# A change to a kernel

A Trainium2 kernel in raw Bass. Each change is traced through the code before it is run; then its result is given, and at the end why.

## The inputs

From the reference program:

~~~python
kernel_name = 'mk_xattn_ffn_d4_seqx_r8_e6ba6d'
~~~

The reference program's inputs, by name, type and shape:

~~~text
x: float32 [4, 256, 128]
ctx_1024: float32 [4, 512, 128]
mask_BxS2_bk0: bool [4, 512]
mask_1x1xSxS2_bk0: bool [1, 1, 256, 512]
mask_BxS2_bf1: bool [4, 512]
L0_xattn_g1: float32 [128]
L0_xattn_b1: float32 [128]
L0_xattn_g2: float32 [128]
L0_xattn_b2: float32 [128]
L0_xattn_Wq: float32 [128, 1024]
L0_xattn_Wkv: float32 [128, 2048]
L0_xattn_Wout: float32 [1024, 128]
L0_ffn_Wg: float32 [128, 8]
L0_ffn_Ws1: float32 [128, 256]
L0_ffn_Ws3: float32 [128, 256]
L0_ffn_Ws2: float32 [256, 128]
L0_ffn_We1: float32 [8, 128, 256]
L0_ffn_We3: float32 [8, 128, 256]
L0_ffn_We2: float32 [8, 256, 128]
L1_xattn_Wq: float32 [128, 128]
L1_xattn_Wk: float32 [128, 128]
L1_xattn_Wv: float32 [128, 128]
L1_xattn_Wo: float32 [128, 128]
L1_xattn_bo: float32 [128]
L1_ffn_routing_W: float32 [8, 128]
L1_ffn_expert_bias: float32 [8]
L1_ffn_sW1: float32 [128, 64]
L1_ffn_sb1: float32 [64]
L1_ffn_sW2: float32 [64, 128]
L1_ffn_sb2: float32 [128]
L1_ffn_rW1: float32 [8, 128, 64]
L1_ffn_rb1: float32 [8, 64]
L1_ffn_rW2: float32 [8, 64, 128]
L1_ffn_rb2: float32 [8, 128]
L2_xattn_Wq: float32 [128, 128]
L2_ffn_W1: float32 [8, 128, 512]
L2_ffn_b1: float32 [8, 512]
L2_ffn_W2: float32 [8, 512, 128]
L2_ffn_b2: float32 [8, 128]
L2_ffn_gate_W: float32 [128, 8]
L2_ffn_shared_W: float32 [128, 128]
L2_ffn_shared_b: float32 [128]
L2_ffn_gamma: float32 [128]
L2_ffn_beta: float32 [128]
L3_xattn_Wq: float32 [128, 128]
L3_xattn_bq: float32 [128]
L3_xattn_Wk: float32 [128, 128]
L3_xattn_bk: float32 [128]
L3_xattn_Wv: float32 [128, 128]
L3_xattn_bv: float32 [128]
L3_xattn_Wo: float32 [128, 128]
L3_xattn_bo: float32 [128]
L3_ffn_gate_w: float32 [128, 4]
L3_ffn_gate_b: float32 [4]
L3_ffn_sw1: float32 [2, 128, 512]
L3_ffn_sb1: float32 [2, 512]
L3_ffn_sw2: float32 [2, 512, 128]
L3_ffn_sb2: float32 [2, 128]
L3_ffn_rw1: float32 [4, 128, 512]
L3_ffn_rb1: float32 [4, 512]
L3_ffn_rw2: float32 [4, 512, 128]
L3_ffn_rb2: float32 [4, 128]
~~~

## The kernel

This version passes the check below. Parts that the changes do not touch are left out, as marked.

~~~python
from contextlib import ExitStack
import concourse.bass as bass
from concourse import mybir
ALU = mybir.AluOpType
ACT = mybir.ActivationFunctionType
F32 = mybir.dt.float32
F32R = mybir.dt.float32r
U8 = mybir.dt.uint8
AX_X = mybir.AxisListType.X
AX_XY = mybir.AxisListType.XY
P = 128
D = 128
EPS = 1e-5
FAR = 1e30
NEVER = 3.0e38
HEADS = 16
MOE = {
# ... lines 18 to 24 left out
def build(nc, a, out):
    B, S, _ = a["x"].shape
    S2 = a["ctx_1024"].shape[1]
    NT, CT = S // P, S2 // P
    KV0 = S2 + S
    HALF = HEADS // 2
    ATT = {
# ... lines 32 to 35 left out
    with ExitStack() as ctx:
        def sb(name, shape, dt=F32):
            return ctx.enter_context(nc.sbuf_tensor(name, shape, dt))
        wq0 = sb("wq0", [P, 1024])
        wkv0 = sb("wkv0", [P, 2048])
        wo0 = sb("wo0", [P, HALF, D])
        wqkv = {t: sb("wqkv_" + t, [P, 3, D]) for t in ("a1", "a3")}
        wo_pad = {t: sb("wo_pad_" + t, [P, 4, D]) for t in ("a1", "a3")}
        wq2 = sb("wq2", [P, D])
        w_up = {"f1": sb("up_f1", [P, 10, 64])}
        w_dn = {"f1": sb("dn_f1", [P, 10, D])}
        big = sb("big", [P, 2 * 8 * 512])
        w_up["f0"] = big[:, 0:9 * 512].rearrange("p (e j f) -> p e j f", e=9, j=2)
        w_dn["f0"] = big[:, 9 * 512:9 * 768].rearrange("p (e c o) -> p e c o", e=9, c=2)
        w_up["f2"] = w_up["f3"] = big_up = big[:, 0:4096].rearrange("p (e f) -> p e f", e=8)
        w_dn["f2"] = w_dn["f3"] = big_dn = big[:, 4096:8192].rearrange("p (e c o) -> p e c o", e=8, c=4)
        w_shared2 = sb("w_shared2", [P, D])
        w_gate = {t: sb("gate_" + t, [P, MOE[t]["routed"]]) for t in MOE}
        b_gate = {"f1": sb("bgate_f1", [P, 8]), "f3": sb("bgate_f3", [P, 4])}
        b_up = {"f1": sb("bup_f1", [P, 5]), "f2": sb("bup_f2", [P, 32]), "f3": sb("bup_f3", [P, 24])}
        b_dn = {"f1": sb("bdn_f1", [9, D]), "f2": sb("bdn_f2", [8, D]), "f3": sb("bdn_f3", [6, D])}
        gb0 = sb("gb0", [P, 4])
        split = sb("split", [P, 2])
        lane8 = sb("lane8", [P, 4])
        bqk3 = sb("bqk3", [P, 2, 4])
# ... lines 61 to 66 stand in the diff
        neg_half = sb("neg_half", [P, 6])
        pos_half = sb("pos_half", [P, 2, 8])
        bias1 = sb("bias1", [P, NT, S2])
        bias2 = sb("bias2", [P, NT, S])
        mask1_u8 = sb("mask1_u8", [P, NT, S2], U8)
        tok = sb("tok", [P, 2, CT + NT, D])
        X = tok[:, :, CT:CT + NT, :]
        nrm = sb("nrm", [P, CT + NT, D])
        stats = sb("stats", [P, CT + NT, 6])
        mv = sb("mv", [P, CT + NT, 2])
        var_eps = sb("var_eps", [P, CT + NT])
        rstd = sb("rstd", [P, CT + NT])
        ctxT = sb("ctxT", [P, 2, S2])
        kvT = sb("kvT", [P, KV0])
        xnT = sb("xnT", [P, 2, S])
        mask_u8 = sb("mask_u8", [P, 2, 2, S2], U8)
        bias0 = sb("bias0", [P, KV0])
# ... lines 84 to 91 left out
        vals = sb("vals", [P, 6, 1024])
# ... lines 93 to 111 left out
        acc = o_raw[:, 0, :].rearrange("p (k d) -> p k d", d=D)
        gl = sb("gl", [P, 2, NT, D])
# ... lines 114 to 117 left out
        ps = ctx.enter_context(nc.psum_tensor("ps", [P, 8, 512], F32))
        def sem(name):
            return ctx.enter_context(nc.semaphore(name))
        w_early, w_rest, w_out = sem("w_early"), sem("w_rest"), sem("w_out")
# ... lines 122 to 130 stand in the diff
                                                "turned", "pt_dve", "y")]
                if t != "a2":
                    names += [t + "_" + n for n in ("pt_act", "av", "o_raw", "linv", "r", "oT",
                                                    "qm_act")]
            else:
                names += [t + "_" + n for n in ("logits", "logit", "r_act", "comb", "up", "act", "down", "y_used")]
                names += ["f0_h"] if t == "f0" else [t + "_" + n for n in ("combT", "combT_sb", "b2", "r_mid")]
        names += ["f1_r_pool", "f2_sh", "f2_gl", "f2_e_stats", "f2_e_rstd"]
        s = {n: sem(n) for n in names}
        nums = sorted(x.num for x in s.values())
        assert nums == list(range(nums[0], nums[0] + len(nums)))
        block = ctx.enter_context(nc.Block())
        def unit(t, u):
            c, rest = divmod(u, NT * ATT[t]["hpc"])
            qt, j = divmod(rest, ATT[t]["hpc"])
# ... lines 146 to 154 left out
        def before(t, r, name):
            once = {"stats": NT, "rstd": 1, "normed": NT, "xT": NT, "xnT": 1, "x_done": NT}[name]
            more = {"stats": CT + NT, "rstd": 1, "normed": CT + NT, "xT": CT, "xnT": 1}.get(name, 0)
            return once * nth(t, r) + more * min(nth(t, r), 2)
# ... lines 159 to 183 left out
        def proj_out(t, j):
            if t == "a0":
# ... lines 186 to 189 left out
                return vals[:, k, 512 * half:512 * half + 512], ps[:, j % 6, :]
# ... lines 191 to 194 left out
        def expert_groups(t):
            e, n = MOE[t]["routed"], MOE[t]["shared"]
            if t == "f1":
# ... lines 198 to 200 left out
            return sum(len(x) for x in groups[:g])
        def down_before(t, u):
            return first_of(expert_groups(t), (u - 8) // MOE[t]["chunks"] + 1)
        def iteration_end(eng, me):
            eng.drain().then_inc(s["ended"], 1)
            eng.wait_ge(go[me], 1)
            eng.sem_clear(go[me])
        n_early, n_rest = [0], [0]
        N_LOAD, N_BIG0, N_BIG = 16 * 10, 16 * 13, 16 * 4
# ... lines 210 to 274 stand in the diff
                for r in range(2):
                    one = bass.ds(2 * i + r, 1)
                    load(tok[:, r, 0:CT, :], a["ctx_1024"][one].rearrange("o (t p) d -> p (o t) d", p=P))
                    load(X[:, r], a["x"][one].rearrange("o (t p) d -> p (o t) d", p=P))
                    load(mask_u8[:, r, 0, :], a["mask0"][one, :].broadcast_to([P, S2]))
                    load(mask_u8[:, r, 1, :], a["mask3"][one, :].broadcast_to([P, S2]))
                    load(ctxT[:, r, :], a["ctxT"][one].rearrange("o d s -> d (o s)"))
                def load_big(which, dst, src):
                    sp.dma_start(dst, src).then_inc(s[which], 16)
                load_big("big0_loaded", w_up["f0"][:, 8, 0, :], a["L0_ffn_Ws1"])
                load_big("big0_loaded", w_up["f0"][:, 8, 1, :], a["L0_ffn_Ws3"])
                load_big("big0_loaded", w_dn["f0"][:, 8], a["L0_ffn_Ws2"].rearrange("(c p) o -> p c o", p=P))
                load_big("big0_loaded", w_up["f0"][:, 0:8, 0, :], a["L0_ffn_We1"].rearrange("e d f -> d e f"))
                load_big("big0_loaded", w_up["f0"][:, 0:8, 1, :], a["L0_ffn_We3"].rearrange("e d f -> d e f"))
                for e in range(8):
                    load_big("big0_loaded", w_dn["f0"][:, e], a["L0_ffn_We2"][e].rearrange("(c p) o -> p c o", p=P))
                sp.wait_ge(s["x_done"], before("f0", 1, "x_done") + NT)
                for e in range(0, 8, 4):
                    load_big("big2_loaded", big_up[:, e:e + 4, :], a["L2_ffn_W1"][e:e + 4].rearrange("e d f -> d e f"))
                    load_big("big2_loaded", big_dn[:, e:e + 4], a["L2_ffn_W2"][e:e + 4].rearrange("e (c p) o -> p e c o", p=P))
                sp.wait_ge(s["x_done"], before("f2", 1, "x_done") + NT)
                load_big("big3_loaded", big_up[:, 0:4, :], a["L3_ffn_rw1"].rearrange("e d f -> d e f"))
                load_big("big3_loaded", big_up[:, 4:6, :], a["L3_ffn_sw1"].rearrange("e d f -> d e f"))
                load_big("big3_loaded", big_dn[:, 0:4], a["L3_ffn_rw2"].rearrange("e (c p) o -> p e c o", p=P))
                load_big("big3_loaded", big_dn[:, 4:6], a["L3_ffn_sw2"].rearrange("e (c p) o -> p e c o", p=P))
                for r in range(2):
                    sp.wait_ge(s["x_done"], before("f3", r, "x_done") + NT)
                    sp.dma_start(out[bass.ds(2 * i + r, 1)].rearrange("o (t p) d -> p (o t) d", p=P), X[:, r]) \
                        .then_inc(s["stored"], 16)
                sp.wait_ge(s["stored"], 32)
                sp.wait_ge(s["ended"], 4)
                sp.sem_clear(range(nums[0], nums[-1] + 1))
                for e in go:
# ... lines 308 to 328 stand in the diff
            for c0, n, w in ((0, 2, 64), (2, HEADS, 8)):
# ... lines 330 to 336 stand in the diff
                                        channel_multiplier=-1).then_inc(consts_ready, 1)
            with pool.Fori(0, B // 2):
                def root(mean_var, tmp, dst, signal):
                    nc.gpsimd.tensor_scalar(tmp, mean_var[:, :, 1], EPS, None, ALU.add).then_inc(s["pool_step"], 1)
                    n_pool[0] += 1
                    pool.wait_ge(s["pool_step"], n_pool[0])
                    nc.gpsimd.tensor_tensor(dst, tmp, neg_half[:, 0:tmp.shape[1]], ALU.pow).then_inc(signal, 1)
                n_pool = [0]
                def ready_next(t, r):
                    n = before(t, r, "stats")
                    if t == "a0":
                        pool.wait_ge(s["stats"], n + CT + NT)
                        root(mv[:], var_eps[:], rstd[:], s["rstd"])
                        n += CT + NT
                    pool.wait_ge(s["stats"], n + NT)
                    root(mv[:, CT:CT + NT, :], var_eps[:, CT:CT + NT], rstd[:, CT:CT + NT], s["rstd"])
                    if t == "f1":
                        pool.wait_ge(s["f1_r_mid"], since(t, r, "r_mid") + 1)
                        nc.gpsimd.tensor_tensor(rt[3][:], rt[2][:], pos_half[:], ALU.pow).then_inc(s["f1_r_pool"], 1)
                ready_next(*RUNS[0])
                for n, (t, r) in enumerate(RUNS):
                    if (t, r) == ("f0", 0):
                        pool.wait_ge(s["x_done"], before(t, r, "x_done"))
                        nc.gpsimd.memset(vals_pad, 0.0).then_inc(s["vals_zeroed"], 1)
                    if n + 1 < len(RUNS):
                        ready_next(*RUNS[n + 1])
                    if t == "f2":
                        pool.wait_ge(s["f2_e_stats"], since(t, r, "e_stats") * NT + NT)
                        root(end_mv[:], end_var[:], end_rstd[:], s["f2_e_rstd"])
                iteration_end(pool, "pool")
        @block.tensor
# ... lines 368 to 380 stand in the diff
                    for k in range(CT):
                        pe.wait_ge(s["normed"], ready + k + 1)
                        tr(ps[:, 7, P * k:P * k + P], nrm[:, k, :], ident[:]).then_inc(s["xT"], 1)
                    ready += CT + NT
                    pe.wait_ge(s["xnT"], seen + 1)
                for k in range(NT):
                    pe.wait_ge(s["normed"], ready + k + 1)
                    tr(ps[:, 7, P * k:P * k + P], nrm[:, CT + k, :], ident[:]).then_inc(s["xT"], 1)
            def route(t, r):
                if t[0] == "a":
                    return
                pe.wait_ge(s["xnT"], before(t, r, "xnT") + 1)
                for k in range(NT):
                    m = mm(ps[:, 7, 8 * k:8 * k + MOE[t]["routed"]], xnT[:, r, P * k:P * k + P], w_gate[t][:],
                           start=True, stop=True)
                if t == "f2":
                    for k in range(NT):
                        m = mm(ps[:, 7, S + P * k:S + P * k + P], xnT[:, r, P * k:P * k + P], w_shared2[:],
                               start=True, stop=True)
                m.then_inc(s[t + "_logits"], 1)
            def projections(t, r):
                for j, (n, lhsT, rhs) in enumerate(proj_jobs(t, r)):
# ... lines 403 to 406 left out
                    mm(ps[:, j % 6, 0:n], lhsT, rhs, start=True, stop=True).then_inc(s[t + "_proj"], 1)
            def stacked_projections(t, r):
                for g in range(4):
                    if g == 2:
                        pe.wait_ge(s["x_done"], before(t, r, "x_done"))
# ... lines 412 to 420 left out
            def q_projection(t, r):
                if nth(t, r):
                    pe.wait_ge(s["x_done"], before(t, r, "x_done"))
# ... lines 424 to 428 left out
            def attention(t, r, after):
# ... lines 430 to 469 left out
                def av(g):
# ... lines 471 to 473 left out
                    if g == 0:
                        if t == "a0":
                            pe.wait_ge(s[t + "_qm"], since(t, r, "qm") + HEADS // 2)
                            pe.wait_ge(s[t + "_qm_act"], since(t, r, "qm_act") + HEADS // 2)
# ... lines 478 to 503 left out
                wo = wo0 if t == "a0" else wo_pad[t]
# ... lines 505 to 510 left out
            def attention2(r, after):
                t = "a2"
                pe.wait_ge(s["x_done"], before(t, r, "x_done"))
                mm(ps[:, 0, 0:S], wq2[:], ctxT[:, r, 0:S], start=True, stop=True).then_inc(s[t + "_proj"], 1)
# ... lines 515 to 517 left out
                mm(ps[:, 6, 0:S], wq2[:], xnT[:, r, :], start=True, stop=True).then_inc(s[t + "_qproj"], 1)
# ... lines 519 to 537 left out
            def mixture(t, r, after):
                cfg = MOE[t]
                ne, nch = cfg["routed"] + cfg["shared"], cfg["chunks"]
                if t == "f2":
                    pe.wait_ge(s["big2_loaded"], N_BIG)
                if t == "f3":
                    pe.wait_ge(s["big3_loaded"], N_BIG)
                groups = expert_groups(t)
                units = [(g, c) for g in range(len(groups)) for c in range(nch)]
                def up(u):
                    g, c = units[u]
                    if u >= 4:
                        pe.wait_ge(s[t + ("_h" if t == "f0" else "_act")], since(t, r, "up") + u - 3)
# ... lines 551 to 561 left out
                def down(g):
                    pe.wait_ge(s[t + ("_h" if t == "f0" else "_act")], since(t, r, "up") + nch * (g + 1))
                    for i, e in enumerate(groups[g]):
# ... lines 565 to 567 left out
                        elif r == 1 and t == "f0":
                            pe.wait_ge(s["x_done"], before(t, r, "x_done"))
# ... lines 570 to 578 left out
                def biases():
                    pe.wait_ge(s["x_done"], before(t, r, "x_done"))
                    pe.wait_ge(s[t + "_comb"], since(t, r, "comb") + 1)
                    for k in range(NT):
                        m = tr(ps[0:ne, 6, P * k:P * k + P], comb[:, r, k, 0:ne], ident[:])
                    m.then_inc(s[t + "_combT"], 1)
                    pe.wait_ge(s[t + "_combT_sb"], since(t, r, "combT_sb") + 1)
                    for k in range(NT):
                        m = mm(ps[:, 6, P * k:P * k + P], combT[0:ne, P * k:P * k + P], b_dn[t][:], start=True, stop=True)
# ... lines 588 to 590 left out
                for g in range(len(groups)):
                    for u in range(nch * (g + 1), min(nch * (g + 2), len(units))):
                        up(u)
                    down(g)
                    if g == 1 and t != "f0":
# ... lines 596 to 601 stand in the diff
                turn_x(*RUNS[0])
                for n, (t, r) in enumerate(RUNS):
                    after = RUNS[n + 1] if n + 1 < len(RUNS) else None
                    if n and RUNS[n - 1][0][0] == "f" and t[0] == "a":
                        pe.wait_ge(s["x_done"], before(t, r, "x_done"))
                    if t == "f0":
                        pe.wait_ge(s["big0_loaded"], N_BIG0)
                        pe.wait_ge(w_rest, n_rest[0])
                    if t[0] == "f":
                        mixture(t, r, after)
                        continue
                    pe.wait_ge(s["xnT"], before(t, r, "xnT") + (2 if t == "a0" else 1))
                    if t == "a2":
                        attention2(r, after)
                        continue
                    if t == "a0":
                        projections(t, r)
                        q_projection(t, r)
                    else:
                        stacked_projections(t, r)
                    attention(t, r, after)
                iteration_end(pe, "pe")
# ... lines 624 to 629 stand in the diff
                U = HEADS * NT
                def exps(u):
                    act.wait_ge(s[t + "_biased"], since(t, r, "biased") + u + 1)
                    p = prob[:, u % 4, 0:nk]
# ... lines 634 to 649 left out
                for i in range(U + 7):
# ... lines 651 to 660 left out
                    if after and i == (U + 4 if after[0] == "f1" else 27):
                        ready_router(*after)
            def stacked(t, g, keys):
                j = 1 if keys else 0
                dst, src = (kst if keys else qst)[:, g, :], stack_out(g, keys)
                if t == "a3":
                    ins = f(dst, src, ACT.Identity, bias=bqk3_split[:, j, g:g + 1], scale=split[:, j:j + 1])
                else:
                    ins = f(dst, src, ACT.Copy, scale=split[:, j:j + 1])
                ins.then_inc(s[t + "_ev_act"], 1)
            def stacked_queries(t, r, h):
                act.wait_ge(s[t + "_ev_dve"], since(t, r, "ev_dve") + 2 * (h // 4) + 2)
                f(qst_m[:, h, :], qst[:, h // 4, :], ACT.Copy, scale=lane8[:, h % 4:h % 4 + 1]) \
                    .then_inc(s[t + "_qm_act"], 1)
            def ready_tokens(t, r):
                n = before(t, r, "xT")
                if t == "a0":
                    act.wait_ge(w_early, n_early[0])
                    act.wait_ge(s["xT"], n + CT + NT)
                    if r == 1:
                        act.wait_ge(s["a0_qproj"], HALF)
                    f(kvT[:, S2:KV0], ps[:, 7, 0:S], ACT.Identity, bias=gb0[:, 3:4], scale=gb0[:, 2:3]) \
                        .then_inc(s["xnT"], 1)
                    return
                act.wait_ge(s["xT"], n + NT)
                nc.scalar.copy(xnT[:, r, :], ps[:, 7, 0:S]).then_inc(s["xnT"], 1)
            def ready_router(t, r):
                if t == "f0":
                    act.wait_ge(s[t + "_logit"], since(t, r, "logit") + 1)
                    f(rt[1][:], logit[:], ACT.Exp, scale=-1.0).then_inc(s[t + "_r_act"], 1)
                elif t == "f1":
# ... lines 692 to 700 left out
                if t == "f2":
                    act.wait_ge(s["f2_sh"], since("f2", r, "sh") + 1)
                    f(gl[:, r], gl[:, r], ACT.Gelu).then_inc(s["f2_gl"], 1)
            def mixture(t, r, after):
                groups, nch = expert_groups(t), MOE[t]["chunks"]
                for u in range(len(groups) * nch):
# ... lines 707 to 720 left out
                    col = e // 2 if t == "f1" else e * nch + c
                    f(h, ps[:, u % 4, 0:S], {"f1": ACT.Silu, "f2": ACT.Gelu, "f3": ACT.Relu}[t],
                      bias=b_up[t][:, col:col + 1]).then_inc(s[t + "_act"], 1)
                if after and t == "f1":
                    ready_router(*after)
            with act.Fori(0, B // 2):
                ready_tokens(*RUNS[0])
                for n, (t, r) in enumerate(RUNS):
# ... lines 729 to 732 left out
                    if t == "a2":
                        act.wait_ge(s[t + "_proj"], since(t, r, "proj") + 1 + NT)
                        nc.scalar.copy(vals[:, 2, 0:S], ps[:, 1, 0:S]).then_inc(s[t + "_ev_act"], 1)
                    elif t == "a0":
                        nj = len(proj_jobs(t))
                        for j in range(1, nj, 2):
                            act.wait_ge(s[t + "_proj"], since(t, r, "proj") + j + 1)
                            dst, src = proj_out(t, j)
                            nc.scalar.copy(dst, src).then_inc(s[t + "_ev_act"], 1)
# ... lines 742 to 757 left out
                    else:
# ... lines 759 to 763 left out
                        if t == "a1":
                            act.wait_ge(s["vals_zeroed"], 1)
                        act.wait_ge(s[t + "_proj"], since(t, r, "proj") + 9)
                        nc.scalar.copy(vals_pad[:, :, :, 0:8], ps[:, 4, :].rearrange("p (k h i) -> p k h i", k=CT, i=8)) \
                            .then_inc(s[t + "_ev_act"], 1)
                        attention(t, r, after)
                iteration_end(act, "act")
# ... lines 771 to 792 stand in the diff
                ins.then_inc(s["dve_step"], 1)
                dve.wait_ge(s["dve_step"], step[0])
            def spread(src, lo, hi):
                for k in range(lo, hi):
                    ins = v.bn_stats(stats[:, k, :], src[:, k, :])
                link(ins)
                for k in range(lo, hi):
                    v.bn_aggr(mv[:, k, :], stats[:, k, :]).then_inc(s["stats"], 1)
            def normed(src, lo, hi, n_rstd):
                dve.wait_ge(s["rstd"], n_rstd)
                for k in range(lo, hi):
                    v.tensor_scalar(nrm[:, k, :], src[:, k, :], mv[:, k, 0:1], rstd[:, k:k + 1], ALU.subtract, ALU.mult) \
                        .then_inc(s["normed"], 1)
            def ready_spread(t, r):
                if nth(t, r) >= 2:
                    dve.wait_ge(s["x_done"], NT * (nth(t, r) - 1))
                dve.wait_ge(s["xT"], before(t, r, "xT"))
# ... lines 810 to 813 left out
            def ready_normed(t, r):
                n, m = before(t, r, "rstd"), before(t, r, "normed")
                if t != "a0":
                    normed(tok[:, r], CT, CT + NT, n + 1)
                    return
                normed(tok[:, r], 0, CT + NT, n + 1)
                dve.wait_ge(s["normed"], m + CT + NT)
                spread(nrm, CT, CT + NT)
                normed(nrm, CT, CT + NT, n + 2)
            def ready_context(t, r):
                if t != "a0":
                    return
                dve.wait_ge(s["xT"], before(t, r, "xT") + CT)
                if r == 1:
                    dve.wait_ge(s["a0_qproj"], HALF)
                v.tensor_scalar(kvT[:, 0:S2], ps[:, 7, 0:S2], gb0[:, 0:1], gb0[:, 1:2], ALU.mult, ALU.add) \
                    .then_inc(s["xnT"], 1)
            def attention(t, r, after):
                nk, hpc, rows, scale = (ATT[t][x] for x in ("nk", "hpc", "rows", "scale"))
                half = nk // P // 2
                U = HEADS * NT
                def add_bias(u):
# ... lines 836 to 840 left out
                    bias = {"a0": bias0[:], "a1": bias1[:, unit(t, u)[1], :], "a3": bias3[:]}[t]
# ... lines 842 to 852 left out
                def inverse(c):
# ... lines 854 to 858 left out
                    for qt in range(NT):
                        ins = v.tensor_copy(linv_wide[:, c % 2, qt, :].rearrange("p (h r) -> p h r", h=hpc),
                                            linv[:, hs, qt:qt + 1].broadcast_to([P, hpc, rows]))
                    ins.then_inc(s[t + "_linv"], 1)
                def scale_out(c):
                    dve.wait_ge(s[t + "_r"], since(t, r, "r") + c + 1)
                    dve.wait_ge(s[t + "_o_raw"], since(t, r, "o_raw") + c + 1)
                    v.tensor_tensor(oT[:, c, :], o_raw[:, c % 2, :], ps[:, 6, S:2 * S], ALU.mult).then_inc(s[t + "_oT"], 1)
                w = NT * hpc
                for i in range(U + 8):
# ... lines 869 to 883 left out
                        ready_logits(*after)
                    if after and i == 30 and after[0] != "f1":
                        ready_weights(*after)
                    if 3 <= i < U + 3:
# ... lines 888 to 894 stand in the diff
                        .then_inc(s["x_done"], 1)
                if after and after[0] == "f1":
                    ready_weights(*after)
            def stacked(t, r, g, keys):
                j = 1 if keys else 0
                dst, src = (kst if keys else qst)[:, g, :], stack_out(g, keys)
                dve.wait_ge(s[t + "_ev_act"], since(t, r, "ev_act") + 2 * g + 2 - j)
                if t == "a3":
                    ins = v.scalar_tensor_tensor(out=dst, in0=src, scalar=bqk3[:, j, g:g + 1], in1=dst, op0=ALU.add,
                                                 op1=ALU.add)
                else:
                    ins = v.tensor_tensor(dst, src, dst, ALU.add)
                ins.then_inc(s[t + "_ev_dve"], 1)
# ... lines 908 to 911 left out
            def attention2(r, after):
# ... lines 913 to 932 left out
                for qt in range(NT):
                    dve.wait_ge(s[t + "_y"], since(t, r, "y") + NT)
                    v.scalar_tensor_tensor(out=X[:, r, qt, :], in0=ps[:, 6, P * qt:P * qt + P], scalar=linv[:, 0, qt:qt + 1],
                                           in1=X[:, r, qt, :], op0=ALU.mult, op1=ALU.add).then_inc(s["x_done"], 1)
                ready_weights(*after)
            def ready_logits(t, r):
                if t[0] == "a":
                    return
                E = MOE[t]["routed"]
# ... lines 942 to 947 left out
                if t in b_gate:
                    for k in range(NT):
                        ins = v.tensor_tensor(logit[:, k, 0:E], b_gate[t][:], lg[:, k, :], ALU.add)
                else:
                    ins = v.tensor_copy(logit[:, :, 0:E], lg)
                ins.then_inc(s[t + "_logit"], 1)
                if t == "f2":
                    for k in range(NT):
                        ins = v.tensor_tensor(gl[:, r, k, :], sb2[:, 0, :], ps[:, 7, S + P * k:S + P * k + P], ALU.add)
                    ins.then_inc(s["f2_sh"], 1)
                dve.wait_ge(s[t + "_logit"], since(t, r, "logit") + 1)
                for k in range(NT):
                    ins = v.max(top8[:, k, :], logit[:, k, :])
                link(ins)
                if t in ("f2", "f3"):
                    for k in range(NT):
                        ins = v.tensor_scalar(rt[1][:, k, :], logit[:, k, :], top8[:, k, 0:1], None, ALU.subtract)
                    ins.then_inc(s[t + "_r_mid"], 1)
                link(v.memset(top8[:, :, 2:8], NEVER))
                for k in range(NT):
                    ins = v.match_replace(cut[:, k, :], top8[:, k, :], logit[:, k, :], -NEVER)
                link(ins)
                link(v.tensor_tensor(rt[0][:], cut[:], logit[:], ALU.not_equal))
            def ready_weights(t, r):
                if t[0] == "a":
                    return
                E = MOE[t]["routed"]
# ... lines 975 to 978 left out
                elif t == "f1":
                    dve.wait_ge(s[t + "_r_act"], since(t, r, "r_act") + 3)
                    v.scalar_tensor_tensor(out=rt[2][:], in0=logit[:], scalar=0.0, in1=rt[1][:], op0=ALU.max,
                                           op1=ALU.add).then_inc(s[t + "_r_mid"], 1)
                    dve.wait_ge(s["f1_r_pool"], since("f1", r, "r_pool") + 1)
                else:
                    dve.wait_ge(s[t + "_r_act"], since(t, r, "r_act") + 1)
                if t == "f1":
                    v.tensor_tensor(comb[:, r, :, 0:E], rt[3][:, :, 0:E], rt[0][:, :, 0:E], ALU.mult).then_inc(s[t + "_comb"], 1)
                else:
                    link(v.tensor_tensor(rt[4][:], rt[3][:], rt[0][:], ALU.mult))
                    link(v.tensor_reduce(rsum[:], (rt[3] if t == "f3" else rt[4])[:], AX_X, ALU.add))
                    link(v.reciprocal(rinv[:], rsum[:]))
                    for k in range(NT):
                        ins = v.tensor_scalar(comb[:, r, k, 0:E], rt[4][:, k, 0:E], rinv[:, k:k + 1],
# ... lines 994 to 999 stand in the diff
                total = acc if t == "f2" else X[:, r]
                if t == "f2":
                    dve.wait_ge(s["f2_gl"], since("f2", r, "gl") + 1)
                    link(v.tensor_scalar(acc, gl[:, r], 0.5, None, ALU.mult))
                def hidden(u):
# ... lines 1005 to 1007 left out
                    v.tensor_tensor(hT[:, u % 8 // 2, u % 2, :], act_tmp[:, u % 4, :], ps[:, u % 4, S:2 * S], ALU.mult) \
                        .then_inc(s[t + "_h"], 1)
                def add_expert(n, e):
                    dve.wait_ge(s[t + "_down"], since(t, r, "down") + n + 1)
                    for k in range(NT):
# ... lines 1013 to 1015 left out
                        v.scalar_tensor_tensor(out=total[:, k, :], in0=ps[:, 4 + n % 2, P * k:P * k + P],
                                               scalar=comb[:, r, k, e:e + 1], in1=total[:, k, :], op0=ALU.mult,
                                               op1=ALU.add).then_inc(s["x_done" if last else t + "_y_used"], 1)
# ... lines 1019 to 1021 left out
                if t == "f0":
                    for u in range(nch):
                        hidden(u)
                for g in range(len(groups)):
                    if t == "f0":
                        for u in range(nch * (g + 1), min(nch * (g + 2), nch * len(groups))):
                            hidden(u)
                    for i, e in enumerate(groups[g]):
                        add_expert(first_of(groups, g) + i, e)
                    if g == 0 and after:
                        ready_spread(*after)
                    if g == 1 and after:
# ... lines 1034 to 1039 stand in the diff
                        ready_weights(*after)
                if t == "f0":
                    return
                dve.wait_ge(s[t + "_b2"], since(t, r, "b2") + 1)
                dve.wait_ge(s[t + "_y_used"], since(t, r, "y_used") + NT * ne)
                for k in range(NT):
                    ins = v.tensor_tensor(total[:, k, :], total[:, k, :], ps[:, 6, P * k:P * k + P], ALU.add)
                    if t == "f2":
                        link(ins)
                    else:
                        ins.then_inc(s["x_done"], 1)
                if t == "f2":
                    for k in range(NT):
                        ins = v.bn_stats(end_stats[:, k, :], acc[:, k, :])
# ... lines 1054 to 1056 left out
                    dve.wait_ge(s["f2_e_rstd"], since("f2", r, "e_rstd") + 1)
                    for k in range(NT):
                        ins = v.tensor_scalar(acc[:, k, :], acc[:, k, :], end_mv[:, k, 0:1], end_rstd[:, k:k + 1],
                                              ALU.subtract, ALU.mult)
                    for j, op in ((1, ALU.mult), (2, ALU.add)):
                        link(ins)
                        for k in range(NT):
                            ins = v.tensor_tensor(acc[:, k, :], acc[:, k, :], sb2[:, j, :], op)
                    link(ins)
                    for k in range(NT):
                        v.tensor_tensor(X[:, r, k, :], X[:, r, k, :], acc[:, k, :], ALU.add).then_inc(s["x_done"], 1)
            with dve.Fori(0, B // 2):
                step[0] = 0
                dve.wait_ge(s["loaded"], N_LOAD)
                ready_spread(*RUNS[0])
                ready_normed(*RUNS[0])
                ready_context(*RUNS[0])
                for n, (t, r) in enumerate(RUNS):
                    after = RUNS[n + 1] if n + 1 < len(RUNS) else None
                    dve.wait_ge(s["x_done"], before(t, r, "x_done"))
                    if t == "f0":
                        dve.wait_ge(w_rest, n_rest[0])
                    if t[0] == "f":
                        mixture(t, r, after)
                        continue
                    if t == "a2":
                        attention2(r, after)
                        continue
                    if t != "a1":
                        v.tensor_scalar(bias0[:, 0:S2], mask_u8[:, r, 0 if t == "a0" else 1, :], -1.0, FAR, ALU.add, ALU.mult)
                    for j in range(0, len(proj_jobs(t)), 2):
                        dve.wait_ge(s[t + "_proj"], since(t, r, "proj") + j + 1)
                        dst, src = proj_out(t, j)
                        v.tensor_copy(dst, src).then_inc(s[t + "_ev_dve"], 1)
                    if t == "a0":
                        for c in range(0, HALF, 2):
                            dve.wait_ge(s[t + "_qproj"], since(t, r, "qproj") + c + 1)
                            for j in range(2):
                                v.tensor_scalar(qm[:, 2 * c + j, :], ps[:, 6, 0:S], rowmask[:, j:j + 1], None, ALU.mult) \
# ... lines 1096 to 1132 left out
~~~

## The check

Each version is built for the chip and then run in the instruction-level simulator with its race detector on. The run must end, and the outputs must be finite and agree with the reference within bounds. A version can fail by a data race, a semaphore race, a deadlock, NaN or inf, wrong values, a read of memory that it has not written, or a refusal by the build. The simulator fills memory that was never written with NaN and refuses most reads of bytes that still belong to an earlier tile.

## Change 1, to the kernel above

~~~diff
--- before.py
+++ after.py
@@ -61,6 +61,7 @@
         bqk3_split = sb("bqk3_split", [P, 2, 4])
         bv_pad = sb("bv_pad", [P, 4])
         bo = {"a1": sb("bo_a1", [P, D]), "a3": sb("bo_a3", [P, D])}
+        bo3_all = sb("bo3_all", [P, D])
         sb2 = sb("sb2", [P, 3, D])
         ident = sb("ident", [P, P])
         rowmask = sb("rowmask", [P, 2 + HEADS])
@@ -122,9 +123,8 @@
         masks = sem("masks")
         zeroed = sem("zeroed")
         consts_ready = sem("consts_ready")
-        setup_dve, setup_pe = sem("setup_dve"), sem("setup_pe")
         go = {e: sem("go_" + e) for e in ("pe", "act", "dve", "pool")}
-        names = ["stats", "rstd", "normed", "xT", "xnT", "x_done", "loaded", "vals_zeroed", "big0_loaded", "big2_loaded", "big3_loaded", "dve_step", "pool_step", "stored", "ended"]
+        names = ["bv_wide", "bv_out", "bo3", "stats", "rstd", "normed", "xT", "xnT", "x_done", "loaded", "vals_zeroed", "big0_loaded", "big2_loaded", "big3_loaded", "dve_step", "pool_step", "stored", "ended"]
         for t in PHASES:
             if t[0] == "a":
                 names += [t + "_" + n for n in ("proj", "ev_dve", "ev_act", "qproj", "qm", "scores", "biased", "exped",
@@ -210,65 +210,6 @@
         N_CONSTS = 1 + NT + 2
         @block.sync
         def _(sp):
-            def early(dst, src):
-                sp.dma_start(dst, src).then_inc(w_early, 16)
-                n_early[0] += 16
-            def rest(dst, src):
-                sp.dma_start(dst, src).then_inc(w_rest, 16)
-                n_rest[0] += 16
-            def col(name):
-                return a[name].rearrange("(p o) -> p o", o=1)
-            for j, n in enumerate(("g1", "b1", "g2", "b2")):
-                early(gb0[:, j:j + 1], col("L0_xattn_" + n))
-            early(wkv0[:], a["L0_xattn_Wkv"])
-            early(wq0[:], a["L0_xattn_Wq"])
-            early(wo0[:], a["L0_xattn_Wout"].rearrange("(c p) o -> p c o", p=P))
-            early(mask1_u8[:], a["mask1"].rearrange("(t p) k -> p t k", p=P))
-            for t, l in (("a1", "L1"), ("a3", "L3")):
-                early(bo[t][:], a[f"{l}_xattn_bo"].rearrange("(o d) -> o d", o=1).broadcast_to([P, D]))
-            sp.wait_ge(zeroed, 5)
-            for t, l in (("a1", "L1"), ("a3", "L3")):
-                wo = a[f"{l}_xattn_WoT"].rearrange("(c j i) o -> j i c o", c=4, j=4)
-                for j in range(4):
-                    early(wo_pad[t][32 * j:32 * j + 8], wo[j])
-            bv = a["L3_xattn_bv"].rearrange("(c j i) -> j i c", c=4, j=4)
-            with nc.allow_non_contiguous_dma(reason="128 biases into columns"):
-                for j in range(4):
-                    early(bv_pad[32 * j:32 * j + 8, :], bv[j])
-            rest(w_gate["f0"][:], a["L0_ffn_Wg"])
-            for t, l in (("a1", "L1"), ("a3", "L3")):
-                for j, n in enumerate("qkv"):
-                    rest(wqkv[t][:, j, :], a[f"{l}_xattn_W{n}T"])
-            with nc.allow_non_contiguous_dma(reason="128 biases into columns"):
-                for j, n in enumerate(("bq", "bk")):
-                    for k in range(4):
-                        early(bqk3[32 * k:32 * k + 32, j, :], a["L3_xattn_" + n].rearrange("(g r) -> r g", r=32))
-            rest(w_gate["f1"][:], a["L1_ffn_routing_WT"])
-            rest(b_gate["f1"][:], a["L1_ffn_expert_bias"].rearrange("(o d) -> o d", o=1).broadcast_to([P, 8]))
-            rest(w_up["f1"][:, 0:8, :], a["L1_ffn_rW1"].rearrange("e d f -> d e f"))
-            rest(w_up["f1"][:, 8, :], a["L1_ffn_sW1"])
-            rest(b_dn["f1"][0:8, :], a["L1_ffn_rb2"])
-            rest(b_dn["f1"][8:9, :], a["L1_ffn_sb2"].rearrange("(o d) -> o d", o=1))
-            rest(wq2[:], a["L2_xattn_WqT"])
-            rest(w_gate["f2"][:], a["L2_ffn_gate_W"])
-            rest(w_shared2[:], a["L2_ffn_shared_W"])
-            rest(b_up["f2"][:], a["L2_ffn_b1c"])
-            rest(b_dn["f2"][:], a["L2_ffn_b2"])
-            for j, n in enumerate(("shared_b", "gamma", "beta")):
-                rest(sb2[:, j, :], a["L2_ffn_" + n].rearrange("(o d) -> o d", o=1).broadcast_to([P, D]))
-            rest(w_gate["f3"][:], a["L3_ffn_gate_w"])
-            rest(b_gate["f3"][:], a["L3_ffn_gate_b"].rearrange("(o d) -> o d", o=1).broadcast_to([P, 4]))
-            rest(b_up["f3"][:, 0:16], a["L3_ffn_rb1c"])
-            rest(b_up["f3"][:, 16:24], a["L3_ffn_sb1c"])
-            rest(b_dn["f3"][0:4, :], a["L3_ffn_rb2"])
-            rest(b_dn["f3"][4:6, :], a["L3_ffn_sb2"])
-            rest(b_up["f1"][:, 0:4], a["L1_ffn_rb1c"])
-            rest(b_up["f1"][0:64, 4:5], col("L1_ffn_sb1"))
-            w2 = a["L1_ffn_rW2"].rearrange("(q two) h o -> two h q o", two=2)
-            pad_dn = w_dn["f1"][:].rearrange("p (q two) o -> p two q o", two=2)
-            rest(pad_dn[0:64, 0, 0:4, :], w2[0])
-            rest(pad_dn[64:128, 1, 0:4, :], w2[1])
-            rest(w_dn["f1"][0:64, 8, :], a["L1_ffn_sW2"])
             with sp.Fori(0, B // 2) as i:
                 def load(dst, src):
                     sp.dma_start(dst, src).then_inc(s["loaded"], 16)
@@ -308,21 +249,16 @@
                     sp.sem_inc(go[e], 1)
         @block.gpsimd
         def _(pool):
-            nc.gpsimd.memset(wo_pad["a1"][:], 0.0).then_inc(zeroed, 1)
-            nc.gpsimd.memset(wo_pad["a3"][:], 0.0).then_inc(zeroed, 1)
-            nc.gpsimd.memset(bv_pad[:], 0.0).then_inc(zeroed, 1)
-            nc.gpsimd.memset(b_up["f1"][:], 0.0).then_inc(zeroed, 1)
-            nc.gpsimd.memset(w_dn["f1"][:], 0.0).then_inc(zeroed, 1)
-            nc.gpsimd.memset(w_up["f1"][:, 9, :], 0.0).then_inc(zeroed, 1)
-            nc.gpsimd.memset(bias0[:], 0.0).then_inc(zeroed, 1)
-            nc.gpsimd.memset(neg_half[:], -0.5).then_inc(zeroed, 1)
-            nc.gpsimd.memset(pos_half[:], 0.5).then_inc(zeroed, 1)
-            nc.gpsimd.memset(ident[:], 0.0).then_inc(zeroed, 1)
-            nc.gpsimd.memset(rowmask[:], 1.0).then_inc(zeroed, 1)
-            nc.gpsimd.memset(bias2[:], 0.0).then_inc(zeroed, 1)
-            pool.wait_ge(zeroed, 12)
+            for tile, value in ((ident, 0.0), (neg_half, -0.5), (rowmask, 1.0)):
+                nc.gpsimd.memset(tile[:], value).then_inc(masks, 1)
+            pool.wait_ge(masks, 3)
             nc.gpsimd.affine_select(out=ident[:], in_=ident[:], compare_op=ALU.not_equal, fill=1.0, base=0,
                                     pattern=[[-1, P]], channel_multiplier=1).then_inc(consts_ready, 1)
+            for tile in (wo_pad["a1"][:], wo_pad["a3"][:], bv_pad[:], b_up["f1"][:], w_dn["f1"][:], w_up["f1"][:, 9, :],
+                         bias0[:], bias2[:]):
+                nc.gpsimd.memset(tile, 0.0).then_inc(zeroed, 1)
+            nc.gpsimd.memset(pos_half[:], 0.5).then_inc(zeroed, 1)
+            pool.wait_ge(zeroed, 9)
             for t in range(NT):
                 nc.gpsimd.affine_select(out=bias2[:, t, :], in_=bias2[:, t, :], compare_op=ALU.is_ge, fill=-FAR,
                                         base=P * t, pattern=[[-1, S]], channel_multiplier=1).then_inc(consts_ready, 1)
@@ -330,7 +266,7 @@
                 m = rowmask[:, c0:c0 + n]
                 nc.gpsimd.affine_select(out=m, in_=m, compare_op=ALU.is_ge, fill=0.0, base=0, pattern=[[-w, n]],
                                         channel_multiplier=1).then_inc(masks, 1)
-            pool.wait_ge(masks, 2)
+            pool.wait_ge(masks, 5)
             for c0, n, w in ((0, 2, 64), (2, HEADS, 8)):
                 m = rowmask[:, c0:c0 + n]
                 nc.gpsimd.affine_select(out=m, in_=m, compare_op=ALU.is_ge, fill=0.0, base=w - 1, pattern=[[w, n]],
@@ -368,13 +304,12 @@
         def _(pe):
             mm, tr = nc.tensor.matmul, nc.tensor.transpose
             pe.wait_ge(consts_ready, N_CONSTS)
-            pe.wait_ge(w_early, n_early[0])
-            pe.wait_ge(setup_dve, 1)
-            for c in range(4):
-                m = mm(ps[:, 0, 0:D], vals[:, c, 0:P], wo_pad["a3"][:, c, :],
-                       start=(c == 0), stop=(c == 3))
-            m.then_inc(setup_pe, 1)
-            pe.wait_ge(setup_dve, 2)
+            def constant_out():
+                pe.wait_ge(s["bv_wide"], 1)
+                pe.wait_ge(s["x_done"], before("f0", 0, "x_done"))
+                for c in range(4):
+                    m = mm(ps[:, 6, 0:D], vals[:, 2 + c, 0:P], wo_pad["a3"][:, c, :], start=(c == 0), stop=(c == 3))
+                m.then_inc(s["bv_out"], 1)
             def turn_x(t, r):
                 ready, seen = before(t, r, "normed"), before(t, r, "xnT")
                 if t == "a0":
@@ -596,6 +531,8 @@
                         biases()
                     if after and g == 2:
                         turn_x(*after)
+                    if (t, r) == ("f0", 0) and g == 5:
+                        constant_out()
                     if after and g == 3:
                         route(*after)
             with pe.Fori(0, B // 2):
@@ -624,6 +561,65 @@
         @block.scalar
         def _(act):
             f = nc.scalar.activation
+            def early(dst, src):
+                act.dma_start(dst, src).then_inc(w_early, 16)
+                n_early[0] += 16
+            def rest(dst, src):
+                act.dma_start(dst, src).then_inc(w_rest, 16)
+                n_rest[0] += 16
+            def col(name):
+                return a[name].rearrange("(p o) -> p o", o=1)
+            for j, n in enumerate(("g1", "b1", "g2", "b2")):
+                early(gb0[:, j:j + 1], col("L0_xattn_" + n))
+            early(wkv0[:], a["L0_xattn_Wkv"])
+            early(wq0[:], a["L0_xattn_Wq"])
+            early(wo0[:], a["L0_xattn_Wout"].rearrange("(c p) o -> p c o", p=P))
+            rest(mask1_u8[:], a["mask1"].rearrange("(t p) k -> p t k", p=P))
+            for t, l in (("a1", "L1"), ("a3", "L3")):
+                rest(bo[t][:], a[f"{l}_xattn_bo"].rearrange("(o d) -> o d", o=1).broadcast_to([P, D]))
+            act.wait_ge(zeroed, 5)
+            for t, l in (("a1", "L1"), ("a3", "L3")):
+                wo = a[f"{l}_xattn_WoT"].rearrange("(c j i) o -> j i c o", c=4, j=4)
+                for j in range(4):
+                    rest(wo_pad[t][32 * j:32 * j + 8], wo[j])
+            bv = a["L3_xattn_bv"].rearrange("(c j i) -> j i c", c=4, j=4)
+            with nc.allow_non_contiguous_dma(reason="128 biases into columns"):
+                for j in range(4):
+                    rest(bv_pad[32 * j:32 * j + 8, :], bv[j])
+            rest(w_gate["f0"][:], a["L0_ffn_Wg"])
+            for t, l in (("a1", "L1"), ("a3", "L3")):
+                for j, n in enumerate("qkv"):
+                    rest(wqkv[t][:, j, :], a[f"{l}_xattn_W{n}T"])
+            with nc.allow_non_contiguous_dma(reason="128 biases into columns"):
+                for j, n in enumerate(("bq", "bk")):
+                    for k in range(4):
+                        rest(bqk3[32 * k:32 * k + 32, j, :], a["L3_xattn_" + n].rearrange("(g r) -> r g", r=32))
+            rest(w_gate["f1"][:], a["L1_ffn_routing_WT"])
+            rest(b_gate["f1"][:], a["L1_ffn_expert_bias"].rearrange("(o d) -> o d", o=1).broadcast_to([P, 8]))
+            rest(w_up["f1"][:, 0:8, :], a["L1_ffn_rW1"].rearrange("e d f -> d e f"))
+            rest(w_up["f1"][:, 8, :], a["L1_ffn_sW1"])
+            rest(b_dn["f1"][0:8, :], a["L1_ffn_rb2"])
+            rest(b_dn["f1"][8:9, :], a["L1_ffn_sb2"].rearrange("(o d) -> o d", o=1))
+            rest(wq2[:], a["L2_xattn_WqT"])
+            rest(w_gate["f2"][:], a["L2_ffn_gate_W"])
+            rest(w_shared2[:], a["L2_ffn_shared_W"])
+            rest(b_up["f2"][:], a["L2_ffn_b1c"])
+            rest(b_dn["f2"][:], a["L2_ffn_b2"])
+            for j, n in enumerate(("shared_b", "gamma", "beta")):
+                rest(sb2[:, j, :], a["L2_ffn_" + n].rearrange("(o d) -> o d", o=1).broadcast_to([P, D]))
+            rest(w_gate["f3"][:], a["L3_ffn_gate_w"])
+            rest(b_gate["f3"][:], a["L3_ffn_gate_b"].rearrange("(o d) -> o d", o=1).broadcast_to([P, 4]))
+            rest(b_up["f3"][:, 0:16], a["L3_ffn_rb1c"])
+            rest(b_up["f3"][:, 16:24], a["L3_ffn_sb1c"])
+            rest(b_dn["f3"][0:4, :], a["L3_ffn_rb2"])
+            rest(b_dn["f3"][4:6, :], a["L3_ffn_sb2"])
+            rest(b_up["f1"][:, 0:4], a["L1_ffn_rb1c"])
+            rest(b_up["f1"][0:64, 4:5], col("L1_ffn_sb1"))
+            w2 = a["L1_ffn_rW2"].rearrange("(q two) h o -> two h q o", two=2)
+            pad_dn = w_dn["f1"][:].rearrange("p (q two) o -> p two q o", two=2)
+            rest(pad_dn[0:64, 0, 0:4, :], w2[0])
+            rest(pad_dn[64:128, 1, 0:4, :], w2[1])
+            rest(w_dn["f1"][0:64, 8, :], a["L1_ffn_sW2"])
             def attention(t, r, after):
                 nk, hpc = ATT[t]["nk"], ATT[t]["hpc"]
                 half = nk // P // 2
@@ -771,22 +767,6 @@
         @block.vector
         def _(dve):
             v = nc.vector
-            dve.wait_ge(consts_ready, N_CONSTS)
-            dve.wait_ge(w_early, n_early[0])
-            v.tensor_scalar(bias1[:], mask1_u8[:], -1.0, FAR, ALU.add, ALU.mult)
-            v.tensor_copy(vals[:, 0:4, 0:P], bv_pad[:].rearrange("p (c o) -> p c o", o=1).broadcast_to([P, 4, P])) \
-                .then_inc(setup_dve, 1)
-            dve.wait_ge(setup_pe, 1)
-            v.tensor_tensor(bo["a3"][:], bo["a3"][:], ps[:, 0, 0:D], ALU.add).then_inc(setup_dve, 1)
-            v.tensor_reduce(lane8[:], rowmask[:, 2:2 + HEADS].rearrange("p (q j) -> p j q", j=4), AX_X, ALU.add)
-            v.tensor_scalar(split[:, 0:1], rowmask[:, 1:2], -1.0, None, ALU.mult)
-            v.tensor_reduce(split[:, 1:2], rowmask[:, 2:2 + HEADS].rearrange("p (a b j) -> p b a j", a=2, b=2)[:, 1],
-                            AX_XY, ALU.add, negate=True).then_inc(setup_dve, 1)
-            dve.wait_ge(setup_dve, 3)
-            for j in range(2):
-                ins = v.tensor_scalar(bqk3_split[:, j, :], bqk3[:, j, :], split[:, j:j + 1], None, ALU.mult)
-            ins.then_inc(setup_dve, 1)
-            dve.wait_ge(setup_dve, 4)
             step = [0]
             def link(ins):
                 step[0] += 1
@@ -888,7 +868,7 @@
                         copy_turned(i - 3)
                 if t != "a0":
                     for k in range(NT):
-                        link(v.tensor_tensor(X[:, r, k, :], X[:, r, k, :], bo[t][:], ALU.add))
+                        link(v.tensor_tensor(X[:, r, k, :], X[:, r, k, :], (bo3_all if t == "a3" else bo[t])[:], ALU.add))
                 dve.wait_ge(s[t + "_y"], since(t, r, "y") + NT)
                 for k in range(NT):
                     v.tensor_tensor(X[:, r, k, :], X[:, r, k, :], ps[:, 6, P * k:P * k + P], ALU.add) \
@@ -994,6 +974,19 @@
                                               1.0 / 3.0 if t == "f0" else 1.0, ALU.mult, ALU.mult)
                     ins.then_inc(s[t + "_comb"], 1)
                 dve.wait_ge(s[t + "_comb"], since(t, r, "comb") + 1)
+            def later_constants():
+                dve.wait_ge(consts_ready, N_CONSTS)
+                v.tensor_copy(vals[:, 2:6, 0:P], bv_pad[:].rearrange("p (c o) -> p c o", o=1).broadcast_to([P, 4, P])) \
+                    .then_inc(s["bv_wide"], 1)
+                v.tensor_scalar(bias1[:], mask1_u8[:], -1.0, FAR, ALU.add, ALU.mult)
+                v.tensor_reduce(lane8[:], rowmask[:, 2:2 + HEADS].rearrange("p (q j) -> p j q", j=4), AX_X, ALU.add)
+                v.tensor_scalar(split[:, 0:1], rowmask[:, 1:2], -1.0, None, ALU.mult)
+                link(v.tensor_reduce(split[:, 1:2], rowmask[:, 2:2 + HEADS].rearrange("p (a b j) -> p b a j", a=2, b=2)[:, 1],
+                                     AX_XY, ALU.add, negate=True))
+                for j in range(2):
+                    v.tensor_scalar(bqk3_split[:, j, :], bqk3[:, j, :], split[:, j:j + 1], None, ALU.mult)
+                dve.wait_ge(s["bv_out"], 1)
+                v.tensor_tensor(bo3_all[:], bo["a3"][:], ps[:, 6, 0:D], ALU.add).then_inc(s["bo3"], 1)
             def mixture(t, r, after):
                 groups, nch = expert_groups(t), MOE[t]["chunks"]
                 ne = first_of(groups, len(groups))
@@ -1034,6 +1027,8 @@
                         ready_normed(*after)
                     if g == 1 and t != "f0":
                         turned_weights()
+                    if (t, r) == ("f0", 0) and g == 5:
+                        later_constants()
                     if g == 3 and after:
                         ready_logits(*after)
                     if g == 4 and after:
~~~

### Trace

1. Hunks in order.
- SBUF: adds `bo3_all` [P, D], 512 bytes per partition.
- Semaphores: `setup_dve` and `setup_pe` go; `bv_wide`, `bv_out` and `bo3` join `names`.
- Sync: every constant DMA (`early`, `rest`) leaves the SP queue.
- Pool: `ident`, `neg_half`, `rowmask` memsets signal `masks` (3). Eight zero memsets plus `pos_half` signal `zeroed` (9). The later mask wait is 5.
- PE: the preamble loses the `w_early` and `setup_dve` waits. `constant_out` uses PSUM bank 6 and is called at (f0, 0), g == 5.
- ACT: now issues the constant DMAs. mask1, bo, wo_pad, bv_pad and bqk3 move from `early` to `rest`.
- DVE: loses its preamble, including `consts_ready`, `w_early` and the setup waits.
- DVE: a3 adds `bo3_all`; `later_constants` runs at (f0, 0), g == 5, writing `vals[:, 2:6, 0:P]`, `bias1`, `lane8`, `split`, `bqk3_split`, `bo3_all`.

2. Pool counts. Three memsets give `masks` = 3, and `pool.wait_ge(masks, 3)` covers the `ident` select and, through `rowmask`, the first rowmask pair. That pair brings 5, matching `pool.wait_ge(masks, 5)`. Zero memsets: wo_pad a1, wo_pad a3, bv_pad, b_up, w_dn, w_up, bias0, bias2 make 8, with pos_half 9, matching the wait. `consts_ready` gets 1 + NT + 2 = N_CONSTS. The counts agree.

3. ACT waits `zeroed` >= 5 before the padded DMAs. The first five memsets in Pool order are wo_pad a1, wo_pad a3, bv_pad, b_up f1 and w_dn f1, which are the zeroed targets loaded afterwards. Pool reaches them without waiting on ACT, so there is no cycle.

4. DVE removed waits: `consts_ready`, `w_early`, `setup_pe`, `setup_dve` 3 and 4. Which early reads depended on them?
- `bias0[:, 0:S2]` is written by DVE in a0 after Pool's memset. DVE has already passed `dve.wait_ge(s["rstd"], n_rstd)`. Pool raised that only after `pool.wait_ge(zeroed, 9)`, so this is ordered.
- `rowmask` in the a0 `qm` products: DVE first waits `a0_qproj`, which PE raises after its own `pe.wait_ge(consts_ready, N_CONSTS)`. Ordered.
- `gb0`: taken next.

5. `gb0` is written by four `early(gb0[:, j:j + 1], ...)` DMAs, now issued by ACT, each adding 16 to `w_early`. Its readers are ACT's `ready_tokens` (columns 2, 3) and DVE's `ready_context` (columns 0, 1). ACT has `act.wait_ge(w_early, n_early[0])`. At that trace point the scalar function has run its `early` calls: 4 + 3 = 7 DMAs, 112. ACT is covered.

6. DVE's first trip: `dve.wait_ge(s["loaded"], N_LOAD)`, `ready_spread(a0, 0)`, `ready_normed(a0, 0)`, `ready_context(a0, 0)`. The last waits `xT` >= CT and, with r = 0, skips the `a0_qproj` wait. Then it runs `v.tensor_scalar(kvT[:, 0:S2], ps[:, 7, 0:S2], gb0[:, 0:1], gb0[:, 1:2], ...)`. Does any link in that chain carry `w_early`?
- `loaded`: raised only by SP DMAs for tok, masks and ctxT, and SP no longer issues or waits for constants.
- `stats` and `rstd`: DVE and Pool. Pool waits only `masks`, `zeroed`, `stats` and its own `pool_step`.
- `normed` is DVE's own. `xT`: PE transposes after `consts_ready` and `normed`; PE's `w_early` wait was deleted.
- The ACT wait leads to the other `xnT` increment, which `ready_context` does not wait on.
Lines 810 to 813 of `ready_spread` are left out. Nothing printed there or elsewhere on DVE puts a `w_early` wait before this read. DVE's first constant wait shown is `w_rest` at f0, much later.

7. What could order it by queue? The DMAs are on the ACT queue and the read is on DVE. By the Trainium skill's DMA page, landed data is known only from the full semaphore increment. The transfers probably land while the large `loaded` transfers run, so values may be right, but the write and read of `gb0` are unordered. With late landing the read meets unwritten bytes. This is a real access pair that nothing orders.

8. PE's weights in a0: `wkv0`, `wq0`, `wo0`. PE waits `xnT` for 2 before `projections`, one of those from ACT after `w_early` and one from DVE. Both are required, so these reads remain ordered.

9. PE's `pe.wait_ge(w_rest, n_rest[0])`: the tensor function stands before the scalar function, where `rest` now runs. If each function is traced at its decorator, the value here is 0 and the wait is empty. Later f0 `down` calls wait for `f0_h`, produced after DVE's own full `w_rest` wait, so most weights stay covered. The `w_gate["f0"]` read in the route for f0 lies in or after attention lines left out, so its ordering cannot be settled. It is a second suspicion of the same kind.

10. `later_constants`: DVE is past `w_rest` at f0, so `bv_pad`, `mask1_u8`, `bqk3` and `bo["a3"]` are loaded. It raises `bv_wide`, then waits `bv_out`. PE's `constant_out` comes after down(5), while DVE has completed add_expert for g 5, so no cycle appears. PE waits `x_done` before writing bank 6, which ties it to a0's last read of that bank. f0 outputs use banks 4 and 5.

11. Does `vals[:, 2:6]` collide with Pool's `vals_pad` memset? `ps[:, 4, :]` holds 512 = CT * 16 * 8, so CT = 4. The definition of `vals_pad` is left out, so the overlap is not decided. `bo3_all` is written and later read on DVE with many waits between. The three new names are in the cleared range, so the second iteration starts from 0.

12. Weighing: the printed chain in step 6 lacks any path from the `gb0` DMAs to DVE's first `ready_context`. It is met at the start of the first iteration, before the f0 places of steps 9 to 11. A detector that goes by ordering should report it on any schedule, even if the bytes have landed. The forecast is a data race on `gb0`, with an unwritten read as the alternative if the DMA is late.

Verdict before the run: it fails with a data race (chance of passing: 6 in 100).

### Result

The version failed with a data race.

~~~text
RaceCondition: Single-core race (core 0)
READ(gb0) without proper synchronization with prior op WRITE(gb0) that updates w_early to 16, but this READ only waited on w_early >= 0. The prior op is SDMA packets on HWDGE queue of Activation (qActDynamicHW) engines 0,1,2,3,4,5,6,7,8,9,10,11,12,13,14,15 (#0 on engine 0).
Prior Instruction I-4970 : ACT DMACopy out=[dt.float32@gb0_set:[[4, 128], [1, 1]]] in=[dt.float32@in_L0_xattn_g1_dram_set:[[1, 128], [1, 1]]] queue=qActDynamicHW mode=Copy oob_is_err=True cce_op=AluOpType.bypass single_packet=False ant_dge_precooked=True  update:S[w_early]+=16
Current Instruction I-6811 : DVE TensorScalarPtr wait:S[xT]>=4 out=[dt.float32@kvT_set:[[768, 128], [1, 512]]] in=[dt.float32@ps_set+3584:[[4096, 128], [1, 512]], dt.float32@gb0_set:[[4, 128], [1, 1]], dt.float32@gb0_set+1:[[4, 128], [1, 1]]] op0=AluOpType.mult reverse0=False op1=AluOpType.add reverse1=False apply_transpose=False is_tensor_scalar_addr=False is_scalar_tensor_tensor=False is_tensor_tensor_scan=False negate_second_output=False  update:S[xnT]++1
~~~

## Trying a fix

Step 6 found this fault: `w_early` reaches 16 from ACT's load of `gb0` column 0, while DVE's `kvT` instruction waits only for `xT` >= 4. The repair tried here gives `ready_context` the full `w_early` count. Step 9's empty PE `w_rest` wait and the `w_gate["f0"]` read need mending too.

~~~diff
--- before.py
+++ after.py
@@ -206,5 +206,5 @@
             eng.wait_ge(go[me], 1)
             eng.sem_clear(go[me])
-        n_early, n_rest = [0], [0]
+        n_early, n_rest = [16 * 7], [16 * 55]
         N_LOAD, N_BIG0, N_BIG = 16 * 10, 16 * 13, 16 * 4
         N_CONSTS = 1 + NT + 2
@@ -326,4 +326,6 @@
                     return
                 pe.wait_ge(s["xnT"], before(t, r, "xnT") + 1)
+                if t == "f0":
+                    pe.wait_ge(w_rest, n_rest[0])
                 for k in range(NT):
                     m = mm(ps[:, 7, 8 * k:8 * k + MOE[t]["routed"]], xnT[:, r, P * k:P * k + P], w_gate[t][:],
@@ -564,8 +566,6 @@
             def early(dst, src):
                 act.dma_start(dst, src).then_inc(w_early, 16)
-                n_early[0] += 16
             def rest(dst, src):
                 act.dma_start(dst, src).then_inc(w_rest, 16)
-                n_rest[0] += 16
             def col(name):
                 return a[name].rearrange("(p o) -> p o", o=1)
@@ -805,4 +805,5 @@
                     return
                 dve.wait_ge(s["xT"], before(t, r, "xT") + CT)
+                dve.wait_ge(w_early, n_early[0])
                 if r == 1:
                     dve.wait_ge(s["a0_qproj"], HALF)
~~~

DVE now waits for all 7 early DMAs, 112, before it reads `gb0`. The fixed totals also give PE the full 55 rest DMAs, 880, although its function stands before the scalar one, and `route` waits for them at f0. ACT's loads depend only on Pool's `zeroed`, so no cycle appears. A miscount would deadlock or leave a race. The left-out `vals_pad` slots and other hidden reads that relied on the old preamble remain the main risk. Chance of passing: 80 in 100.

The patched version passed the check.

The run confirms that the patched lines leave no fault that the check finds; the patched version was not run on a chip. The DVE wait cures the `gb0` race, and the constants stay on ACT's queue. DVE's first `kvT` write now also waits for `wkv0`, `wq0` and `wo0`. The totals 7 and 55 are kept by hand. No run tested the `w_rest` edits alone, and the need for the one in `route` rests on left-out lines.

## Why change 1 failed

The deciding rule is from the Trainium skill's DMA page: data has landed only when the full semaphore increment has arrived. Before the change, `dve.wait_ge(w_early, n_early[0])` in DVE's preamble protected this read. A chip is exposed as well, because a late `gb0` DMA would give a wrong scale and bias. The small early transfers may usually land in time; not run.

The trace in hindsight. The forecast of the trace was right, and step 6 decided it. The recounts of steps 2 and 5 hold.

Step 9's second doubt, `w_gate["f0"]` read in `route`, rested partly on left-out lines. The failing run stopped before it could show it, so it is a likely fault that no run showed. The patched version does not have it, since `route` waits for the full `w_rest` total, and the PE wait before the mixture now has that total too.

The doubt in step 11 about `vals_pad` stays open on the printed text, because its definition is left out. The patch does not touch those lines, and the passing run reported no race there.

To carry over. When a wait on loaded constants is removed, whether or not the DMAs change queue, list every engine that reads each loaded constant. For each, find a wait chain to its first read from a full semaphore count that covers the DMA; another engine's wait helps only if the reader waits on something signalled after it. Check also that a count summed while the code is traced is complete where each wait uses it.
